# A change to a kernel

A Trainium2 kernel in raw Bass. Each change is traced through the code before it is run; then its result is given, and at the end why.

## The inputs

From the reference program:

~~~python
kernel_name = 'mk_gnn_resnorm_d4_gnn_r32_1d32cd'
~~~

The reference program's inputs, by name, type and shape:

~~~text
x: float32 [3125, 128]
src: int32 [50000]
dst: int32 [50000]
edge_attr_64: float32 [50000, 64]
edge_type_32: int32 [50000]
edge_type_8: int32 [50000]
edge_weight: float32 [50000]
node_type_16: int32 [3125]
L0_gnn_lin_neigh_w: float32 [3, 128, 128]
L0_gnn_lin_root_w: float32 [3, 128, 128]
L0_gnn_lin_root_b: float32 [3, 128]
L0_gnn_ln_w: float32 [3, 128]
L0_gnn_ln_b: float32 [3, 128]
L1_gnn_We1: float32 [64, 128]
L1_gnn_be1: float32 [128]
L1_gnn_We2: float32 [128, 128]
L1_gnn_be2: float32 [128]
L1_gnn_Wt: float32 [1, 128]
L1_gnn_bt: float32 [128]
L1_gnn_Wn1: float32 [256, 128]
L1_gnn_bn1: float32 [128]
L1_gnn_Wn2: float32 [128, 128]
L1_gnn_bn2: float32 [128]
L2_gnn_W1: float32 [8, 128, 128]
L2_gnn_Wl1: float32 [128, 128]
L2_gnn_b1: float32 [128]
L2_gnn_W2: float32 [8, 128, 128]
L2_gnn_Wl2: float32 [128, 128]
L2_gnn_b2: float32 [128]
L3_gnn_Wk: float32 [2, 16, 128, 128]
L3_gnn_Wq: float32 [2, 16, 128, 128]
L3_gnn_Wv: float32 [2, 16, 128, 128]
L3_gnn_Wa: float32 [2, 16, 128, 128]
L3_gnn_Watt: float32 [2, 8, 32, 16, 16]
L3_gnn_Wmsg: float32 [2, 8, 32, 16, 16]
L3_gnn_pri: float32 [2, 8, 32]
L3_gnn_skip: float32 [2, 16]
L3_gnn_ln_g: float32 [2, 128]
L3_gnn_ln_b: float32 [2, 128]
L3_gnn_ff_w: float32 [128, 128]
L3_gnn_ff_b: float32 [128]
~~~

## The kernel

This version passes the check below. Parts that the changes do not touch are left out, as marked.

~~~python
from contextlib import ExitStack
import concourse.bass as bass
from concourse import mybir
ALU = mybir.AluOpType
ACT = mybir.ActivationFunctionType
AX = mybir.AxisListType
F32 = mybir.dt.float32
I32 = mybir.dt.int32
ds = bass.ds
P = 128
N = 3125
E = 50000
H = 128
NB = -(-N // P)
NP = NB * P
LAST = N - (NB - 1) * P
BANKS = -(-NB // 4)
U = 16
HALF = U // 2
QUADS = U // 4
TILES = 4 * -(-E // (4 * P))
# ... lines 22 to 27 stand in the diff
CROWS = 125
CCOLS = E // CROWS
L0 = 3
R8 = 8
T32 = 32
NT = 16
HEADS = 8
HS = H // HEADS
EDIM = 64
CHUNKS = P // HEADS
GSTEPS = STEPS // CHUNKS
BIG = 1e30
EPS = 1e-5
STAGE = 4
class Signal:
    def __init__(self, sem):
        self.sem, self.base = sem, 0
    def at(self, count):
        return count + self.base
class Chain:
    def __init__(self, eng, mark):
        self.eng, self.mark, self.n = eng, mark, 0
    def __call__(self, inst):
        self.n += 1
        inst.then_inc(self.mark.sem, 1)
        self.eng.wait_ge(self.mark.sem, self.mark.at(self.n))
    def close(self):
        self.mark.base += self.n
def trips(eng, body, n=TRIPS):
    body(0, True)
    with eng.Fori(1, n) as i:
        body(i, False)
def span(k):
    return 512 * k, min(NP, 512 * k + 512), range(4 * k, min(NB, 4 * k + 4))
def build(nc, A, out):
    ctx = ExitStack()
    with ctx:
        def sb(name, shape, dt=F32):
            return ctx.enter_context(nc.sbuf_tensor(name, shape, dt))
        def signal(name):
            return Signal(ctx.enter_context(nc.semaphore(name)))
        def dram(name, shape, dt=F32):
            return nc.dram_tensor(name, shape, dt, kind="Internal").ap()
# ... lines 71 to 77 stand in the diff
        zeros = sb("zeros", [P, 512])
        ones = sb("ones", [P, P])
        shift = sb("shift", [P, 2, P])
        head_mask = sb("head_mask", [P, HEADS])
        blk4_i = sb("blk4_i", [P, ALL_QUADS], I32)
        tile_i = sb("tile_i", [P, STEPS], I32)
        src_s = sb("src_s", [P, STEPS])
        dl_s = sb("dl_s", [P, STEPS])
        t32_s = sb("t32_s", [P, STEPS])
        t8_s = sb("t8_s", [P, STEPS])
        w_s = sb("w_s", [P, STEPS])
# ... lines 89 to 92 left out
        Xn = sb("Xn", [P, NB, H])
        Lx = sb("Lx", [P, NB, H])
        XT = sb("XT", [P, NP])
        Hn = sb("Hn", [P, NB, H])
        HF = sb("HF", [P, NP])
        G = sb("G", [P, U, 2 * H])
# ... lines 99 to 101 left out
        wts = sb("wts", [P, 6, H])
        vecs = sb("vecs", [P, 16])
        bc = sb("bc", [P, 2, H])
        brow = sb("brow", [1, H])
        arena = sb("arena", [P, 24500])
        ps = ctx.enter_context(nc.psum_tensor("ps", [P, 8, 512], F32))
        acc, misc = ps[:, 0:7, :], ps[:, 7, :]
        accf = acc.rearrange("p a b -> p (a b)")
        acc_nodes = accf[:, 0:NP].rearrange("p (b f) -> p b f", f=H)
        loaded = signal("loaded")
# ... lines 112 to 122 left out
        turned = signal("turned")
        evac = signal("evac")
        made = signal("made")
        copied = signal("copied")
        mixed = signal("mixed")
        centred = signal("centred")
        squared = signal("squared")
        varied = signal("varied")
        rooted = signal("rooted")
        ring_in = [signal(f"ring_in{u}") for u in range(HALF)]
        ring_out = [signal(f"ring_out{u}") for u in range(U)]
        edge_out = [signal(f"edge_out{u}") for u in range(2)]
# ... lines 135 to 155 left out
        with nc.Block() as block:
            @block.gpsimd
            def _(pool):
                ch = Chain(pool, pdone)
                pool.memset(zeros[:, :], 0.0).then_inc(consts.sem, 1)
# ... lines 161 to 183 left out
                sp.dma_start(fields_w, A["edge_w"].rearrange("(c p) k -> p c k", c=TCH)).then_inc(stored.sem, 16)
# ... lines 185 to 189 left out
            def _(pe):
# ... lines 191 to 194 left out
                for f in range(5):
                    for c in range(TCH):
                        rows = fields_f[:, c, :, f] if f < 4 else fields_w[:, c, :]
                        mm = pe.matmul(acc[:, f, 0:STEPS], rows, select[:, c, :], start=(c == 0), stop=(c == TCH - 1))
# ... lines 199 to 267 left out
        loaded.base, stored.base, consts.base, made.base, turned.base, mixed.base, copied.base = 16, 64, 9, 1, 6, 1, 1
        def onehots(dve, weight, after=None):
# ... lines 270 to 288 left out
        def gathers(pool, tab, width, free=None):
# ... lines 290 to 325 left out
        def turn_nodes(pe, source, need):
            for k in range(BANKS):
                need(k)
                for b in span(k)[2]:
                    mm = pe.transpose(accf[:, b * P:(b + 1) * P],
                                      source[:, b, :] if len(source.shape) == 3 else source[:, b * P:(b + 1) * P], ident[:, :])
                mm.then_inc(turned.sem, 1)
        def normalise(ch, dve, src, dst):
            mean, var = red[:, 0, :], red[:, 1, :]
            def over(v):
                return v.unsqueeze(2).to_broadcast([P, NB, H])
            ch(dve.tensor_reduce(mean, src, AX.X, ALU.add))
            ch(dve.tensor_scalar(mean, mean, 1.0 / H, None, ALU.mult))
            dve.tensor_tensor(dst, src, over(mean), ALU.subtract).then_inc(centred.sem, 1)
            dve.wait_ge(squared.sem, squared.at(1))
            ch(dve.tensor_reduce(var, arena[:, 0:NP].rearrange("p (b f) -> p b f", f=H), AX.X, ALU.add))
            dve.tensor_scalar(var, var, 1.0 / H, EPS, ALU.mult, ALU.add).then_inc(varied.sem, 1)
            dve.wait_ge(rooted.sem, rooted.at(1))
            ch(dve.reciprocal(var, var))
            return dve.tensor_tensor(dst, dst, over(var), ALU.mult)
        def normalise_act(act, dst):
            act.wait_ge(centred.sem, centred.at(1))
            act.activation(arena[:, 0:NP], dst.rearrange("p b f -> p (b f)"), ACT.Square).then_inc(squared.sem, 1)
            act.wait_ge(varied.sem, varied.at(1))
            act.activation(red[:, 1, :], red[:, 1, :], ACT.Sqrt).then_inc(rooted.sem, 1)
# ... lines 351 to 356 left out
                def _(act):
                    normalise_act(act, Xn[:, :, :])
                @block.vector
                def _(dve):
                    ch = Chain(dve, vdone)
                    if prepare is not None:
                        prepare(ch, dve)
                    ch(normalise(ch, dve, Xn[:, :, :], Xn[:, :, :]))
                    ch.close()
            normalised()
        def load_phase_part(sp, loads):
            for dst_ap, src_ap in loads:
                sp.dma_start(dst_ap, src_ap).then_inc(loaded.sem, 16)
        def table_phase(src, scale=1.0, bias=0.0, loads=(), w=None, row=None, index=None):
            with nc.Block() as block:
                @block.sync
                def _(sp):
                    load_phase_part(sp, loads)
                    if w is not None:
                        sp.wait_ge(copied.sem, copied.at(BANKS))
                        sp.dma_start(table.rearrange("(b p) f -> p b f", p=P),
                                     HF[:, :].rearrange("p (b f) -> p b f", f=H)).then_inc(stored.sem, 16)
                        sp.wait_ge(stored.sem, stored.at(16))
                @block.tensor
                def _(pe):
                    turn_nodes(pe, src[:, :, :], lambda k: None)
                    if w is not None:
                        pe.wait_ge(loaded.sem, loaded.at(16 * len(loads)))
                        for k in range(BANKS):
                            a, b, blocks = span(k)
                            pe.wait_ge(evac.sem, evac.at(k + 1))
# ... lines 388 to 390 left out
                            for b in blocks:
                                mm = pe.matmul(accf[:, b * P:(b + 1) * P], XT[:, b * P:(b + 1) * P], w,
                                               start=(row is None), stop=True, skip_group_check=True)
                            mm.then_inc(made.sem, 1)
                @block.scalar
                def _(act):
                    act.wait_ge(loaded.sem, loaded.at(16 * len(loads)))
                    for k in range(BANKS):
                        a, b, _ = span(k)
                        act.wait_ge(turned.sem, turned.at(k + 1))
                        act.activation(XT[:, a:b], accf[:, a:b], ACT.Identity, scale=scale, bias=bias).then_inc(evac.sem, 1)
                @block.vector
                def _(dve):
                    ch = Chain(dve, vdone)
                    if index is not None:
                        ch(dve.scalar_tensor_tensor(w1_f, src_s[:, :], float(index[1]), index[0][:, :], ALU.mult, ALU.add))
                        ch(dve.tensor_copy(idx_s[:, :], w1_f))
                    if w is not None:
                        for k in range(BANKS):
                            a, b, _ = span(k)
                            dve.wait_ge(made.sem, made.at(k + 1))
                            dve.tensor_copy(HF[:, a:b], accf[:, a:b]).then_inc(copied.sem, 1)
                    ch.close()
            loaded.base += 16 * len(loads)
            turned.base += BANKS
            evac.base += BANKS
            if w is not None:
                made.base += BANKS
# ... lines 419 to 432 stand in the diff
                    if root is not None:
                        for b in range(NB):
                            pe.matmul(accf[:, b * P:(b + 1) * P], XT[:, b * P:(b + 1) * P], root, start=False, stop=False,
# ... lines 436 to 446 stand in the diff
                                pe.matmul(misc[:, ds(b, 1)], o, ones[:, 0:1], start=False, stop=False, skip_group_check=True)
                            mm = pe.matmul(accf[:, ds(b * P, P)], o, G[:, u, 0:H],
                                           start=False, stop=False, skip_group_check=True)
# ... lines 450 to 456 stand in the diff
            return ap.rearrange("(a f) -> a f", a=1)
        def over_nodes(ap):
# ... lines 459 to 464 stand in the diff
        for l in range(L0):
            loads += [(vecs[:, l:l + 1], col(A["L0_gnn_ln_w"][l])), (vecs[:, 3 + l:4 + l], col(A["L0_gnn_ln_b"][l]))]
        for l in range(L0):
            if l == 0:
# ... lines 469 to 475 stand in the diff
                    sp.dma_start(brow[:, :], one_row(A["L0_gnn_lin_root_b"][l])).then_inc(loaded.sem, 16)
                @block.scalar
                def _(act):
                    act.wait_ge(mixed.sem, mixed.at(1))
                    act.activation(Hn[:, :, :].rearrange("p b f -> p (b f)"), HF[:, :], ACT.Relu).then_inc(evac.sem, 1)
                    normalise_act(act, Hn[:, :, :])
                @block.tensor
                def _(pe):
                    pe.wait_ge(loaded.sem, loaded.at(16))
                    pe.wait_ge(copied.sem, copied.at(1))
                    fill_rows(pe, brow[:, :])
                    for b in range(NB):
                        mm = pe.matmul(accf[:, b * P:(b + 1) * P], XT[:, b * P:(b + 1) * P], wts[:, 3 + l, :], start=False,
                                       stop=True, skip_group_check=True)
                    mm.then_inc(made.sem, 1)
                @block.vector
                def _(dve):
                    ch = Chain(dve, vdone)
                    if l == 0:
                        ch(dve.tensor_scalar(rsum[:, :], misc[:, 0:NB], 1.0, None, ALU.max))
                        ch(dve.reciprocal(rsum[:, :], rsum[:, :]))
                    hf = HF[:, :].rearrange("p (b f) -> p b f", f=H)
                    dve.tensor_tensor(hf, acc_nodes, full(rsum[:, :]), ALU.mult).then_inc(copied.sem, 1)
                    dve.wait_ge(copied.sem, copied.at(1))
                    dve.wait_ge(made.sem, made.at(1))
                    dve.tensor_tensor(hf, hf, acc_nodes, ALU.add).then_inc(mixed.sem, 1)
                    dve.wait_ge(evac.sem, evac.at(1))
                    ch(normalise(ch, dve, Hn[:, :, :], Hn[:, :, :]))
                    if l == L0 - 1:
                        ch(dve.tensor_tensor(Hn[:, :, :], Hn[:, :, :], bc[:, 0:1, :].to_broadcast([P, NB, H]), ALU.mult))
                        ch(dve.tensor_tensor(Hn[:, :, :], Hn[:, :, :], bc[:, 1:2, :].to_broadcast([P, NB, H]), ALU.add))
                        ch(dve.tensor_tensor(Xn[:, :, :], Xn[:, :, :], Hn[:, :, :], ALU.add))
                    ch.close()
            loaded.base += 16
            for s in (evac, made, mixed, copied):
                s.base += 1
# ... lines 512 to 623 stand in the diff
            with nc.Block() as block:
                @block.gpsimd
                def _(pool):
                    gathers(pool, table, H)
                @block.sync
                def _(sp):
                    def body(i, first):
                        for u in range(U):
                            j = i * U + u
                            t = nc.values_load(tile_i[0:1, ds(j, 1)], engines=(sp.engine,), min_val=0, max_val=TILES - 1,
                                               skip_runtime_bounds_check_because="a tile number by construction")
                            if u % 4 == 0 and not (first and u < HALF):
                                sp.wait_ge(mixed.sem, mixed.at(i * QUADS + u // 4 - 1))
                            sp.dma_start(share[:, u % HALF, :], edge_part[ds(t, 1), :, :].rearrange("a e f -> (a e) f")).then_inc(ring_in[u % HALF].sem, 16)
                    trips(sp, body)
                @block.vector
                def _(dve):
                    def join(i, q, first):
                        n = i * QUADS + q
                        r = 4 * (q % 2)
                        for u in range(4 * q, 4 * q + 4):
                            dve.wait_ge(gathered[u].sem, gathered[u].at(16 * (i + 1)))
                            dve.wait_ge(ring_in[u % HALF].sem, ring_in[u % HALF].at(32 * i + 16 * (u // HALF) + 16))
                        if not (first and q < 2):
                            dve.wait_ge(evac.sem, evac.at(n - 1))
                        dve.tensor_tensor(hidden[:, r:r + 4, :], share[:, r:r + 4, :], G[:, 4 * q:4 * q + 4, 0:H], ALU.add).then_inc(mixed.sem, 1)
                    onehots(dve, None, join)
                @block.scalar
                def _(act):
                    def body(i, first):
                        for q in range(QUADS):
                            n = i * QUADS + q
                            r = 4 * (q % 2)
                            act.wait_ge(mixed.sem, mixed.at(n + 1))
                            if not (first and q < 2):
                                act.wait_ge(quad_done.sem, quad_done.at(n - 1))
                            act.activation(relu_h[:, r:r + 4, :], hidden[:, r:r + 4, :], ACT.Relu).then_inc(evac.sem, 1)
                    trips(act, body)
                @block.tensor
                def _(pe):
                    fill_rows(pe, None)
                    pe.matmul(misc[:, 0:NB], ident[:, :], zeros[:, 0:NB], start=True, stop=False, skip_group_check=True)
                    def body(i, first):
                        for u in range(U):
                            if u % 4 == 0:
                                blocks = quad_blocks(pe, i * QUADS + u // 4)
                                pe.wait_ge(onehot_ready.sem, onehot_ready.at(i * QUADS + u // 4 + 1))
                                pe.wait_ge(evac.sem, evac.at(i * QUADS + u // 4 + 1))
                            o, b = onehot[:, u % HALF, :], blocks[u % 4]
                            pe.matmul(misc[:, ds(b, 1)], o, ones[:, 0:1], start=False, stop=False, skip_group_check=True)
                            mm = pe.matmul(accf[:, ds(b * P, P)], relu_h[:, u % HALF, :], o,
                                           start=False, stop=False, skip_group_check=True)
                            if u % 4 == 3:
                                mm.then_inc(quad_done.sem, 1)
# ... lines 678 to 683 left out
            with nc.Block() as block:
                @block.scalar
                def _(act):
                    for k in range(BANKS):
                        a, b, _ = span(k)
                        act.activation(HF[:, a:b], accf[:, a:b], ACT.Copy).then_inc(evac.sem, 1)
                @block.tensor
                def _(pe):
                    for k in range(BANKS):
                        pe.wait_ge(evac.sem, evac.at(k + 1))
                        for b in span(k)[2]:
                            mm = pe.matmul(accf[:, b * P:(b + 1) * P], HF[:, b * P:(b + 1) * P], Wn2, start=True, stop=True)
                        mm.then_inc(made.sem, 1)
                @block.vector
                def _(dve):
# ... lines 699 to 703 left out
                    dve.wait_ge(made.sem, made.at(BANKS))
# ... lines 705 to 709 left out
        if STAGE >= 3:
# ... lines 711 to 714 left out
            def relation_table_phase(src, W, Wl_dram, b_dram):
                table_phase(src, loads=[(relw, W.rearrange("i r o -> i (r o)")), (Wl, Wl_dram), (brow[:, :], one_row(b_dram))],
                            index=(t8_s, R8))
                with nc.Block() as block:
                    @block.tensor
                    def _(pe):
                        for b in range(NB):
                            for c in range(2):
                                n = 2 * b + c
                                if n >= 8:
                                    pe.wait_ge((evac if c == 0 else copied).sem, (evac if c == 0 else copied).at(b - 3))
# ... lines 726 to 728 left out
                    def _(act):
                        for b in range(NB):
                            act.wait_ge(made.sem, made.at(2 * b + 1))
                            if b >= RING:
                                act.wait_ge(ring_out[b % RING].sem, ring_out[b % RING].at(16 * (b // RING)))
                            act.activation(rows8[:, b % RING, 0:512], ps[:, 2 * b % 8, :], ACT.Copy).then_inc(evac.sem, 1)
                    @block.vector
                    def _(dve):
                        for b in range(NB):
                            dve.wait_ge(made.sem, made.at(2 * b + 2))
                            if b >= RING:
                                dve.wait_ge(ring_out[b % RING].sem, ring_out[b % RING].at(16 * (b // RING)))
                            dve.tensor_copy(rows8[:, b % RING, 512:1024], ps[:, (2 * b + 1) % 8, :]).then_inc(copied.sem, 1)
# ... lines 742 to 759 left out
                def _(act):
                    act.activation(Hn[:, :, :].rearrange("p b f -> p (b f)"), accf[:, 0:NP], ACT.Relu)
# ... lines 762 to 764 left out
        if STAGE >= 4:
# ... lines 766 to 797 left out
            def typed_phase(W, src, dst, node_major):
                with nc.Block() as block:
# ... lines 800 to 802 left out
                        def body(i, first):
                            for r in range(2):
                                t = 2 * i + r
                                if not first:
                                    sp.wait_ge(made.sem, made.at(t - 1))
                                sp.dma_start(type_w[:, r, :], W[ds(t, 1), :, :].rearrange("a f o -> (a f) o")).then_inc(ring_in[r].sem, 16)
# ... lines 809 to 812 left out
                        def body(i, first):
                            for r in range(2):
                                t = 2 * i + r
                                if not first:
                                    dve.wait_ge(made.sem, made.at(t - 1))
                                dve.scalar_tensor_tensor(masked[:, r, :], types_bc, iota_row[:, ds(t, 1)], src,
                                                         ALU.is_equal, ALU.mult).then_inc(mixed.sem, 1)
                        trips(dve, body, NT // 2)
                    @block.tensor
                    def _(pe):
                        fill_rows(pe, None)
                        def body(i, first):
                            for r in range(2):
# ... lines 826 to 828 left out
                                if node_major:
                                    for b in range(NB):
                                        mm = pe.matmul(accf[:, b * P:(b + 1) * P], masked[:, r, b * P:(b + 1) * P], type_w[:, r, :],
                                                       start=False, stop=False, skip_group_check=True)
                                else:
                                    for k in range(BANKS):
                                        a, b, _ = span(k)
                                        mm = pe.matmul(accf[:, a:b], type_w[:, r, :], masked[:, r, a:b],
# ... lines 837 to 841 left out
                        def _(act):
                            act.wait_ge(made.sem, made.at(NT))
                            act.activation(dst, accf[:, 0:NP], ACT.Copy)
# ... lines 845 to 849 left out
            def key_value_table_phase(l):
                kT, vT = HF[:, :], Hn[:, :, :].rearrange("p b f -> p (b f)")
                with nc.Block() as block:
# ... lines 853 to 858 left out
                        def body(i, first):
                            for q in range(4):
                                sp.wait_ge(copied.sem, copied.at(4 * i + q + 1))
                                sp.dma_start(table32.rearrange("(n t) f -> n t f", t=T32)[ds(i * P, P), q * 8:(q + 1) * 8, :],
                                             rows32[:, q, :, :]).then_inc(ring_out[q].sem, 16)
# ... lines 864 to 868 left out
                        def body(i, first):
                            if not first:
                                pool.wait_ge(made.sem, made.at(4 * i))
                            pool.tensor_copy(node_cols[:, 0, :], kT[:, ds(i * P, P)]).then_inc(idx_ready.sem, 1)
                            if not first:
                                pool.wait_ge(turned.sem, turned.at(4 * i))
                            pool.tensor_copy(node_cols[:, 1, :], vT[:, ds(i * P, P)]).then_inc(go.sem, 1)
                        trips(pool, body, NB)
                    @block.tensor
                    def _(pe):
                        pe.wait_ge(centred.sem, centred.at(2))
                        def body(i, first):
                            for q in range(4):
# ... lines 882 to 887 left out
                                for c in range(2):
                                    mm = pe.matmul(ps[:, s + c, :], node_cols[:, 0, :],
# ... lines 890 to 895 left out
                                for c in range(2):
                                    mm = pe.matmul(ps[:, s + 2 + c, :], node_cols[:, 1, :],
# ... lines 898 to 939 left out
            def score_phase():
                with nc.Block() as block:
                    @block.gpsimd
                    def _(pool):
                        def free(pool, i, h):
                            pool.wait_ge(mixed.sem, mixed.at(i * QUADS - QUADS + 2 * h + 2))
                            for q in range(2 * h, 2 * h + 2):
                                pool.wait_ge(ring_out[q].sem, ring_out[q].at(16 * i))
                        gathers(pool, table32, 2 * H, free)
                    @block.sync
                    def _(sp):
                        def body(i, first):
                            for q in range(QUADS):
                                for u in range(4 * q, 4 * q + 4):
                                    sp.wait_ge(gathered[u].sem, gathered[u].at(16 * (i + 1)))
                                sp.dma_start(values[ds(i * U + 4 * q, 4), :, :].rearrange("a e f -> e a f"),
                                             G[:, 4 * q:4 * q + 4, H:2 * H]).then_inc(ring_out[q].sem, 16)
# ... lines 957 to 987 left out
                        def body(i, first):
                            for q in range(QUADS):
                                n = i * QUADS + q
                                act.wait_ge(quad_done.sem, quad_done.at(n + 1))
                                if not (first and q < 2):
                                    act.wait_ge(made.sem, made.at(n - 1))
                                act.activation(onehotT[:, q % 2, :], ps[:, q, :], ACT.Copy).then_inc(evac.sem, 1)
                        trips(act, body)
                    @block.tensor
                    def _(pe):
                        def turn(i, q, fresh):
# ... lines 999 to 1002 left out
                            for c in range(4):
                                mm = pe.transpose(ps[:, q, c * P:(c + 1) * P], onehot[:, 4 * (q % 2) + c, :], ident[:, :])
                            mm.then_inc(quad_done.sem, 1)
                        def query(i, q, fresh):
# ... lines 1007 to 1011 left out
                            for c, b in enumerate(blocks):
                                mm = pe.matmul(ps[:, 4 + q, c * P:(c + 1) * P], onehotT[:, q % 2, c * P:(c + 1) * P],
                                               Qn_flat[:, ds(b * P, P)], start=True, stop=True)
                            mm.then_inc(made.sem, 1)
                        def body(i, first):
                            for q in range(QUADS):
                                turn(i, q, first)
                                if not (first and q < 1):
                                    query(i if q >= 1 else i - 1, (q - 1) % QUADS, first)
# ... lines 1021 to 1030 left out
            def turn_steps(pe, t):
                for k in range(7):
                    for g in range(4 * k, min(GSTEPS, 4 * k + 4)):
                        mm = pe.transpose(accf[:, g * P:(g + 1) * P], t[:, g, :], ident[:, :])
# ... lines 1035 to 1120 left out
                    def _(act):
                        act.wait_ge(copied.sem, copied.at(3))
                        act.activation(scan_in, scan_in, ACT.Exp).then_inc(evac.sem, 1)
# ... lines 1124 to 1139 left out
            def message_phase():
                with nc.Block() as block:
                    @block.sync
                    def _(sp):
                        def body(i, first):
                            for q in range(QUADS):
                                if not first:
                                    sp.wait_ge(mixed.sem, mixed.at(i * QUADS + q - 3))
                                sp.dma_start(vals[:, 4 * q:4 * q + 4, :],
                                             values[ds(i * U + 4 * q, 4), :, :].rearrange("a e f -> e a f")).then_inc(ring_in[q].sem, 16)
# ... lines 1150 to 1161 left out
                    def _(pe):
                        fill_rows(pe, None)
                        pe.matmul(misc[:, 0:NB * HEADS], ident[:, :], zeros[:, 0:NB * HEADS], start=True, stop=False, skip_group_check=True)
                        def body(i, first):
                            for q in range(QUADS):
                                blocks = quad_blocks(pe, i * QUADS + q)
                                pe.wait_ge(mixed.sem, mixed.at(i * QUADS + q + 1))
                                for c, b in enumerate(blocks):
# ... lines 1170 to 1172 left out
                                    mm = pe.matmul(accf[:, ds(b * P, P)], o, msgs[:, 4 * (q % 2) + c, :],
                                                   start=False, stop=False, skip_group_check=True)
                                mm.then_inc(quad_done.sem, 1)
# ... lines 1176 to 1180 left out
            for l in range(2):
# ... lines 1182 to 1185 left out
                        def _(pool):
                            pool.tensor_copy(Lx[:, :, :], Xn[:, :, :])
# ... lines 1188 to 1209 left out
                with nc.Block() as block:
                    @block.sync
                    def _(sp):
                        sp.dma_start(skip_bc, over_nodes(A["L3_gnn_skip"][l])).then_inc(loaded.sem, 16)
                        sp.dma_start(types_n, A["node_type_rows"]).then_inc(loaded.sem, 16)
                        sp.dma_start(g_bc, over_nodes(A["L3_gnn_ln_g"][l])).then_inc(loaded.sem, 16)
                        sp.dma_start(b_bc, over_nodes(A["L3_gnn_ln_b"][l])).then_inc(loaded.sem, 16)
                    @block.scalar
                    def _(act):
                        act.activation(Hn[:, :, :].rearrange("p b f -> p (b f)"), accf[:, 0:NP], ACT.Sigmoid).then_inc(evac.sem, 1)
                        act.wait_ge(loaded.sem, loaded.at(64))
                        act.activation(skip_bc, skip_bc, ACT.Sigmoid).then_inc(evac.sem, 1)
                        normalise_act(act, Hn[:, :, :])
                    @block.vector
                    def _(dve):
                        ch = Chain(dve, vdone)
                        dve.wait_ge(loaded.sem, loaded.at(64))
                        dve.wait_ge(evac.sem, evac.at(2))
# ... lines 1228 to 1245 left out
                def _(pe):
                    fill_rows(pe, brow[:, :])
                    for b in range(NB):
                        pe.matmul(accf[:, b * P:(b + 1) * P], XT[:, b * P:(b + 1) * P], ff_w, start=False, stop=False, skip_group_check=True)
            residual_norm_phase(lambda ch, dve: ch(dve.tensor_tensor(Xn[:, :, :], Xn[:, :, :], acc_nodes, ALU.add)))
        with nc.Block() as block:
            @block.sync
            def _(sp):
                sp.dma_start(out[0:(NB - 1) * P, :].rearrange("(b p) f -> p b f", p=P), Xn[:, 0:NB - 1, :]).then_inc(stored.sem, 16)
                sp.dma_start(out[(NB - 1) * P:N, :], Xn[0:LAST, NB - 1, :]).then_inc(stored.sem, 16)
                sp.wait_ge(stored.sem, stored.at(32))
def kernel(**inputs):
    import numpy as np
    import concourse.bacc as bacc
    from concourse.bass_utils import run_bass_kernel_spmd
    a = {k: np.asarray(v) for k, v in inputs.items()}
    ints = np.stack([a["src"], a["dst"], a["edge_type_32"], a["edge_type_8"]], axis=1)
    pad = np.full((EP - E, 4), 0, ints.dtype)
    pad[:, 1] = -1
    attr = a["edge_attr_64"]
    types = np.concatenate([a["node_type_16"], np.zeros(NP - N, a["node_type_16"].dtype)])
    arrays = {
# ... lines 1268 to 1274 stand in the diff
        "L2_W1": np.ascontiguousarray(a["L2_gnn_W1"].transpose(1, 0, 2)),
        "L2_W2": np.ascontiguousarray(a["L2_gnn_W2"].transpose(1, 0, 2)),
        "L3_Watt": np.ascontiguousarray(a["L3_gnn_Watt"].transpose(0, 1, 3, 2, 4)).reshape(2, H, T32 * HS),
        "L3_Wmsg": np.ascontiguousarray(a["L3_gnn_Wmsg"].transpose(0, 1, 3, 2, 4)).reshape(2, H, T32 * HS),
    }
    used = set(_PLAIN_STAGE1) | (set(_PLAIN_STAGE2) if STAGE >= 2 else set()) | (set(_PLAIN_STAGE3) if STAGE >= 3 else set()) \
        | (set(_PLAIN_STAGE4) if STAGE >= 4 else set())
    for name in sorted(used):
        arrays[name] = a[name]
    nc = bacc.Bacc("TRN2", target_bir_lowering=False, num_devices=1)
    aps = {k: nc.dram_tensor(k, v.shape, mybir.dt.from_np(v.dtype), kind="ExternalInput").ap() for k, v in arrays.items()}
# ... lines 1286 to 1290 left out
_PLAIN_STAGE2 = ("L1_gnn_We1", "L1_gnn_be1", "L1_gnn_We2", "L1_gnn_be2", "L1_gnn_Wt", "L1_gnn_bt", "L1_gnn_Wn1", "L1_gnn_bn1",
# ... lines 1292 to 1295 left out
~~~

## The check

Each version is built for the chip and then run in the instruction-level simulator with its race detector on. The run must end, and the outputs must be finite and agree with the reference within bounds. A version can fail by a data race, a semaphore race, a deadlock, NaN or inf, wrong values, a read of memory that it has not written, or a refusal by the build. The simulator fills memory that was never written with NaN and refuses most reads of bytes that still belong to an earlier tile.

## Change 1, to the kernel above

~~~diff
--- before.py
+++ after.py
@@ -22,6 +22,7 @@
 STEPS = -(-(-(-E // P) + NB - 1) // U) * U
 TRIPS = STEPS // U
 ALL_QUADS = STEPS // 4
+SHARE_TILES = 2 * 2 * ALL_QUADS
 EP = TILES * P
 TCH = 4
 TROWS = TILES // TCH
@@ -71,7 +72,7 @@
         table = dram("table", [NP, H])
         table8 = dram("table8", [NP * R8, H])
         table32 = dram("table32", [NP * T32, 2 * H])
-        edge_part = dram("edge_part", [TILES, P, H])
+        edge_part = dram("edge_part", [SHARE_TILES, P, H])
         values = dram("values", [STEPS, P, H])
         ident = sb("ident", [P, P])
         iota_row = sb("iota_row", [P, P])
@@ -419,14 +420,16 @@
                 copied.base += BANKS
                 stored.base += 16
         w1_f = arena[:, 24000:24000 + STEPS]
-        def aggregate_phase(tab, weight, root=None, row=None, sums=None):
+        def aggregate_phase(tab, weight, root=None, row=None, sums=None, edges=None):
             with nc.Block() as block:
                 @block.gpsimd
                 def _(pool):
                     gathers(pool, tab, H)
                 @block.vector
                 def _(dve):
-                    onehots(dve, weight)
+                    onehots(dve, weight, edges.join if edges else None)
+                    if edges:
+                        edges.join_last(dve)
                 @block.tensor
                 def _(pe):
                     fill_rows(pe, row)
@@ -436,11 +439,17 @@
                                       skip_group_check=True)
                     if sums:
                         pe.matmul(misc[:, 0:NB], ident[:, :], zeros[:, 0:NB], start=True, stop=False, skip_group_check=True)
+                    if edges:
+                        pe.wait_ge(loaded.sem, loaded.at(16 * edges.LOADS))
                     def body(i, first):
                         for u in range(U):
                             if u % 4 == 0:
                                 blocks = quad_blocks(pe, i * QUADS + u // 4)
+                                if edges:
+                                    edges.hidden(pe, i, u // 4, first)
                                 pe.wait_ge(onehot_ready.sem, onehot_ready.at(i * QUADS + u // 4 + 1))
+                            if u % 4 == 2 and edges:
+                                edges.output(pe, i, u // 4, first)
                             pe.wait_ge(gathered[u].sem, gathered[u].at(16 * (i + 1)))
                             o, b = onehot[:, u % HALF, :], blocks[u % 4]
                             if sums:
@@ -450,7 +459,18 @@
                             if u % 4 == 3:
                                 mm.then_inc(quad_done.sem, 1)
                     trips(pe, body)
+                    if edges:
+                        edges.products_last(pe)
+                if edges:
+                    @block.sync
+                    def _(sp):
+                        edges.transfers(sp)
+                    @block.scalar
+                    def _(act):
+                        edges.activations(act)
             gather_pass_over()
+            if edges:
+                edges.over()
         def col(ap):
             return ap.rearrange("(p a) -> p a", a=1)
         def one_row(ap):
@@ -459,6 +479,133 @@
             return ap.partition_broadcast(P)
         def full(v):
             return v.unsqueeze(2).to_broadcast([P, NB, H])
+        class EdgeShare:
+            PAIR = 2 * P
+            LOADS = 7
+            half_a, half_b = misc[:, 0:PAIR], misc[:, PAIR:2 * PAIR]
+            attrT = arena[0:EDIM, 0:4 * PAIR].rearrange("p (r e) -> p r e", r=4)
+            ts_bc = arena[:, 1024:1024 + 4 * PAIR].rearrange("p (r e) -> p r e", r=4)
+            hid = arena[:, 2048:2048 + 2 * PAIR].rearrange("p (r e) -> p r e", r=2)
+            tw = arena[:, 2560:2560 + 2 * PAIR].rearrange("p (r e) -> p r e", r=2)
+            ef = arena[:, 3072:3072 + 2 * PAIR].rearrange("p (r e) -> p r e", r=2)
+            zout = arena[:, 3584:3584 + 2 * PAIR].rearrange("p (r e) -> p r e", r=2)
+            We2, Wn1b = arena[:, 4096:4224], arena[:, 4224:4352]
+            we1 = arena[0:EDIM, 4352:4480]
+            be1, be2, wt_c, bt_c = (vecs[:, 8 + r:9 + r] for r in range(4))
+            def __init__(self, part):
+                self.pair0 = part * ALL_QUADS
+            def load(self, sp, i, q, first):
+                n = i * QUADS + q
+                edge = (i * QUADS + (self.pair0 + q)) * self.PAIR
+                if not first:
+                    sp.wait_ge(made.sem, made.at(n - 3))
+                sp.dma_start(self.attrT[:, q, :], A["edge_attr_T"][:, ds(edge, self.PAIR)]).then_inc(ring_in[q].sem, 16)
+                if not first:
+                    sp.wait_ge(mixed.sem, mixed.at(n - 3))
+                sp.dma_start(self.ts_bc[:, q, :], A["edge_times"][ds(edge, self.PAIR)].partition_broadcast(P)).then_inc(ring_in[4 + q].sem, 16)
+            def store(self, sp, i, q):
+                sp.wait_ge(centred.sem, centred.at(i * QUADS + q + 1))
+                sp.dma_start(edge_part[ds((i * QUADS + (self.pair0 + q)) * 2, 2), :, :].rearrange("t e f -> e t f"),
+                             self.zout[:, q % 2, :].rearrange("p (t f) -> p t f", t=2)).then_inc(edge_out[q % 2].sem, 16)
+            def transfers(self, sp):
+                for dst_ap, src_ap in ((self.we1, A["L1_gnn_We1"]), (self.We2, A["L1_gnn_We2"]), (self.Wn1b, A["L1_gnn_Wn1"][H:2 * H, :]),
+                                       (self.be1, col(A["L1_gnn_be1"])), (self.be2, col(A["L1_gnn_be2"])),
+                                       (self.wt_c, A["L1_gnn_Wt"].rearrange("a f -> f a")), (self.bt_c, col(A["L1_gnn_bt"]))):
+                    sp.dma_start(dst_ap, src_ap).then_inc(loaded.sem, 16)
+                def body(i, first):
+                    for q in range(QUADS):
+                        self.load(sp, i, q, first)
+                        if q == 3:
+                            self.store(sp, i, 0)
+                        elif not first:
+                            self.store(sp, i - 1, q + 1)
+                trips(sp, body)
+                for q in range(1, QUADS):
+                    self.store(sp, TRIPS - 1, q)
+                for r in range(2):
+                    sp.wait_ge(edge_out[r].sem, edge_out[r].at(16 * (ALL_QUADS // 2)))
+            def second(self, pe, m, r):
+                pe.wait_ge(evac.sem, evac.at(m + 1))
+                pe.matmul(self.half_b, self.We2, self.hid[:, r, :], start=True, stop=True, skip_group_check=True).then_inc(turned.sem, 1)
+            def third(self, pe, m, r):
+                pe.wait_ge(copied.sem, copied.at(m + 1))
+                for c in range(2):
+                    mm = pe.matmul(self.half_a[:, c * P:(c + 1) * P], self.ef[:, r, c * P:(c + 1) * P], self.Wn1b, start=True, stop=True,
+                                   skip_group_check=True)
+                mm.then_inc(rooted.sem, 1)
+            def hidden(self, pe, i, q, first):
+                n = i * QUADS + q
+                if not (first and q < 3):
+                    pe.wait_ge(centred.sem, centred.at(n - 2))
+                if not (first and q < 1):
+                    if q == 2 and first:
+                        pe.wait_ge(squared.sem, squared.at(n - 1))
+                    elif q == 1 and first:
+                        pe.wait_ge(evac.sem, evac.at(n))
+                    self.second(pe, n - 1, (q + 1) % 2)
+                pe.wait_ge(ring_in[q].sem, ring_in[q].at(16 * (i + 1)))
+                pe.matmul(self.half_a, self.we1, self.attrT[:, q, :], start=True, stop=True, skip_group_check=True).then_inc(made.sem, 1)
+            def output(self, pe, i, q, first):
+                n = i * QUADS + q
+                if not (first and q < 2):
+                    pe.wait_ge(squared.sem, squared.at(n))
+                    self.third(pe, n - 2, q % 2)
+            def products_last(self, pe):
+                m = ALL_QUADS - 1
+                pe.wait_ge(centred.sem, centred.at(m - 1))
+                self.second(pe, m, m % 2)
+                pe.wait_ge(squared.sem, squared.at(m + 1))
+                self.third(pe, m - 1, (m - 1) % 2)
+                pe.wait_ge(centred.sem, centred.at(m))
+                self.third(pe, m, m % 2)
+            def take_b(self, act, m, r, used):
+                if used:
+                    act.wait_ge(rooted.sem, rooted.at(m - 1))
+                act.activation(self.ef[:, r, :], self.half_b, ACT.Identity, bias=self.be2).then_inc(squared.sem, 1)
+            def take_output(self, act, m, r, stores):
+                act.wait_ge(rooted.sem, rooted.at(m + 1))
+                if stores is not None:
+                    act.wait_ge(edge_out[r].sem, edge_out[r].at(stores))
+                act.activation(self.zout[:, r, :], self.half_a, ACT.Copy).then_inc(centred.sem, 1)
+            def activations(self, act):
+                act.wait_ge(loaded.sem, loaded.at(16 * self.LOADS))
+                def body(i, first):
+                    for q in range(QUADS):
+                        n = i * QUADS + q
+                        r = q % 2
+                        act.wait_ge(made.sem, made.at(n + 1))
+                        act.activation(self.hid[:, r, :], self.half_a, ACT.Relu, bias=self.be1).then_inc(evac.sem, 1)
+                        if not (first and q < 1):
+                            self.take_b(act, n - 1, (q + 1) % 2, not (first and q < 3))
+                        act.wait_ge(ring_in[4 + q].sem, ring_in[4 + q].at(16 * (i + 1)))
+                        if not (first and q < 2):
+                            act.wait_ge(copied.sem, copied.at(n - 1))
+                        act.activation(self.tw[:, r, :], self.ts_bc[:, q, :], ACT.Sigmoid, scale=self.wt_c, bias=self.bt_c).then_inc(mixed.sem, 1)
+                        if not (first and q < 2):
+                            self.take_output(act, n - 2, r, None if first and q < 4 else 32 * i + 16 * ((q - 2) // 2))
+                trips(act, body)
+                m = ALL_QUADS - 1
+                act.wait_ge(turned.sem, turned.at(m + 1))
+                self.take_b(act, m, m % 2, True)
+                for m in range(ALL_QUADS - 2, ALL_QUADS):
+                    self.take_output(act, m, m % 2, 16 * (m // 2))
+            def mix(self, dve, m, r):
+                dve.wait_ge(squared.sem, squared.at(m + 1))
+                dve.wait_ge(mixed.sem, mixed.at(m + 1))
+                dve.tensor_tensor(self.ef[:, r, :], self.ef[:, r, :], self.tw[:, r, :], ALU.mult).then_inc(copied.sem, 1)
+            def join(self, i, q, first):
+                if not (first and q < 1):
+                    self.mix(nc.vector, i * QUADS + q - 1, (q + 1) % 2)
+            def join_last(self, dve):
+                self.mix(dve, ALL_QUADS - 1, (ALL_QUADS - 1) % 2)
+            def over(self):
+                loaded.base += 16 * self.LOADS
+                for s in (made, evac, turned, copied, rooted, centred, squared, mixed):
+                    s.base += ALL_QUADS
+                for s in ring_in[0:8]:
+                    s.base += 16 * TRIPS
+                for s in edge_out:
+                    s.base += 16 * (ALL_QUADS // 2)
         loads = [(wts[:, 0:3, :], A["L0_neigh"].rearrange("l f o -> f l o")),
                  (wts[:, 3:6, :], A["L0_root"].rearrange("l f o -> f l o")),
                  (bc[:, 0, :], over_nodes(A["L0_gnn_ln_w"][L0 - 1])), (bc[:, 1, :], over_nodes(A["L0_gnn_ln_b"][L0 - 1]))]
@@ -469,7 +616,7 @@
                 table_phase(Xn, loads=loads, w=wts[:, 0, :])
             else:
                 table_phase(Hn, scale=vecs[:, l - 1:l], bias=vecs[:, 2 + l:3 + l], w=wts[:, l, :])
-            aggregate_phase(table, w_s, sums=(l == 0))
+            aggregate_phase(table, w_s, sums=(l == 0), edges=EdgeShare(l - 1) if l else None)
             with nc.Block() as block:
                 @block.sync
                 def _(sp):
@@ -512,112 +659,10 @@
             normalised()
         residual_norm_phase()
         if STAGE >= 2:
-            GROUP = 4 * P
-            GROUPS = TILES // 4
-            attrT = arena[0:EDIM, 0:2 * GROUP].rearrange("p (r e) -> p r e", r=2)
-            ts_bc = arena[:, 1024:1024 + 2 * GROUP].rearrange("p (r e) -> p r e", r=2)
-            hid = arena[:, 2048:2048 + 2 * GROUP].rearrange("p (r e) -> p r e", r=2)
-            tw = arena[:, 3072:3072 + 2 * GROUP].rearrange("p (r e) -> p r e", r=2)
-            ef = arena[:, 4096:4096 + 2 * GROUP].rearrange("p (r e) -> p r e", r=2)
-            zout = arena[:, 5120:5120 + 2 * GROUP].rearrange("p (r e) -> p r e", r=2)
-            we1 = arena[0:EDIM, 6144:6144 + H]
-            We2, Wn1a, Wn1b, Wn2 = (wts[:, r, :] for r in range(4))
-            be1, be2, wt_c, bt_c = (vecs[:, r:r + 1] for r in range(4))
-            loads = [(we1, A["L1_gnn_We1"]), (We2, A["L1_gnn_We2"]), (Wn1a, A["L1_gnn_Wn1"][0:H, :]),
-                     (Wn1b, A["L1_gnn_Wn1"][H:2 * H, :]), (Wn2, A["L1_gnn_Wn2"]), (be1, col(A["L1_gnn_be1"])),
-                     (be2, col(A["L1_gnn_be2"])), (wt_c, A["L1_gnn_Wt"].rearrange("a f -> f a")), (bt_c, col(A["L1_gnn_bt"])),
+            Wn1a, Wn2 = wts[:, 0, :], wts[:, 1, :]
+            loads = [(Wn1a, A["L1_gnn_Wn1"][0:H, :]), (Wn2, A["L1_gnn_Wn2"]),
                      (brow[:, :], one_row(A["L1_gnn_bn1"])), (bc[:, 0, :], over_nodes(A["L1_gnn_bn2"]))]
-            times = A["edge_w"].rearrange("t e -> (t e)")
-            with nc.Block() as block:
-                @block.sync
-                def _(sp):
-                    load_phase_part(sp, loads)
-                    def body(i, first):
-                        for r in range(2):
-                            g = i * 2 + r
-                            if not first:
-                                sp.wait_ge(made.sem, made.at(g - 1))
-                            sp.dma_start(attrT[:, r, :], A["edge_attr_T"][:, ds(g * GROUP, GROUP)]).then_inc(ring_in[r].sem, 16)
-                            if not first:
-                                sp.wait_ge(mixed.sem, mixed.at(g - 1))
-                            sp.dma_start(ts_bc[:, r, :], times[ds(g * GROUP, GROUP)].partition_broadcast(P)).then_inc(ring_in[2 + r].sem, 16)
-                    trips(sp, body, GROUPS // 2)
-                @block.tensor
-                def _(pe):
-                    pe.wait_ge(loaded.sem, loaded.at(16 * len(loads)))
-                    def body(i, first):
-                        for r in range(2):
-                            g = i * 2 + r
-                            pe.wait_ge(ring_in[r].sem, ring_in[r].at(16 * (i + 1)))
-                            if not first:
-                                pe.wait_ge(evac.sem, evac.at(g - 1))
-                            pe.matmul(ps[:, r, :], we1, attrT[:, r, :], start=True, stop=True).then_inc(made.sem, 1)
-                        for r in range(2):
-                            g = i * 2 + r
-                            pe.wait_ge(evac.sem, evac.at(g + 1))
-                            if not first:
-                                pe.wait_ge(copied.sem, copied.at(g - 1))
-                            pe.matmul(ps[:, 2 + r, :], We2, hid[:, r, :], start=True, stop=True).then_inc(turned.sem, 1)
-                        for r in range(2):
-                            g = i * 2 + r
-                            pe.wait_ge(copied.sem, copied.at(g + 1))
-                            if not first:
-                                pe.wait_ge(centred.sem, centred.at(g - 1))
-                            for c in range(4):
-                                mm = pe.matmul(ps[:, 4 + r, c * P:(c + 1) * P], ef[:, r, c * P:(c + 1) * P], Wn1b, start=True, stop=True)
-                            mm.then_inc(rooted.sem, 1)
-                    trips(pe, body, GROUPS // 2)
-                @block.scalar
-                def _(act):
-                    act.wait_ge(loaded.sem, loaded.at(16 * len(loads)))
-                    def body(i, first):
-                        for r in range(2):
-                            g = i * 2 + r
-                            act.wait_ge(made.sem, made.at(g + 1))
-                            if not first:
-                                act.wait_ge(turned.sem, turned.at(g - 1))
-                            act.activation(hid[:, r, :], ps[:, r, :], ACT.Relu, bias=be1).then_inc(evac.sem, 1)
-                        for r in range(2):
-                            g = i * 2 + r
-                            act.wait_ge(ring_in[2 + r].sem, ring_in[2 + r].at(16 * (i + 1)))
-                            if not first:
-                                act.wait_ge(copied.sem, copied.at(g - 1))
-                            act.activation(tw[:, r, :], ts_bc[:, r, :], ACT.Sigmoid, scale=wt_c, bias=bt_c).then_inc(mixed.sem, 1)
-                        for r in range(2):
-                            g = i * 2 + r
-                            act.wait_ge(rooted.sem, rooted.at(g + 1))
-                            if not first:
-                                act.wait_ge(edge_out[r].sem, edge_out[r].at(16 * i))
-                            act.activation(zout[:, r, :], ps[:, 4 + r, :], ACT.Copy).then_inc(centred.sem, 1)
-                    trips(act, body, GROUPS // 2)
-                @block.vector
-                def _(dve):
-                    def body(i, first):
-                        for r in range(2):
-                            g = i * 2 + r
-                            dve.wait_ge(turned.sem, turned.at(g + 1))
-                            dve.wait_ge(mixed.sem, mixed.at(g + 1))
-                            if not first:
-                                dve.wait_ge(rooted.sem, rooted.at(g - 1))
-                            dve.scalar_tensor_tensor(ef[:, r, :], ps[:, 2 + r, :], be2, tw[:, r, :], ALU.add, ALU.mult).then_inc(copied.sem, 1)
-                    trips(dve, body, GROUPS // 2)
-                @block.gpsimd
-                def _(pool):
-                    def body(i, first):
-                        for r in range(2):
-                            g = i * 2 + r
-                            pool.wait_ge(centred.sem, centred.at(g + 1))
-                            pool.dma_start(edge_part[ds(g * 4, 4), :, :].rearrange("t e f -> e t f"),
-                                           zout[:, r, :].rearrange("p (t f) -> p t f", t=4)).then_inc(edge_out[r].sem, 16)
-                    trips(pool, body, GROUPS // 2)
-                    for r in range(2):
-                        pool.wait_ge(edge_out[r].sem, edge_out[r].at(16 * (GROUPS // 2)))
-            loaded.base += 16 * len(loads)
-            for s in (made, evac, turned, copied, rooted, centred, mixed):
-                s.base += GROUPS
-            for s in ring_in[0:4] + edge_out:
-                s.base += 16 * (GROUPS // 2)
-            table_phase(Xn, w=Wn1a, row=brow[:, :])
+            table_phase(Xn, loads=loads, w=Wn1a, row=brow[:, :])
             share = arena[:, 0:HALF * H].rearrange("p (r f) -> p r f", r=HALF)
             hidden = arena[:, 2048:2048 + HALF * H].rearrange("p (r f) -> p r f", r=HALF)
             relu_h = arena[:, 4096:4096 + HALF * H].rearrange("p (r f) -> p r f", r=HALF)
@@ -1268,7 +1313,8 @@
         "x": a["x"], "dst": a["dst"],
         "edge_ints": np.ascontiguousarray(np.concatenate([ints, pad])).reshape(TILES, P * 4),
         "edge_w": np.concatenate([a["edge_weight"], np.zeros(EP - E, a["edge_weight"].dtype)]).reshape(TILES, P),
-        "edge_attr_T": np.ascontiguousarray(np.concatenate([attr, np.zeros((EP - E, EDIM), attr.dtype)]).T),
+        "edge_attr_T": np.ascontiguousarray(np.concatenate([attr, np.zeros((SHARE_TILES * P - E, EDIM), attr.dtype)]).T),
+        "edge_times": np.concatenate([a["edge_weight"], np.zeros(SHARE_TILES * P - E, a["edge_weight"].dtype)]),
         "node_type": types, "node_type_rows": np.ascontiguousarray(types.reshape(NB, P).T),
         "L0_neigh": np.ascontiguousarray(a["L0_gnn_lin_neigh_w"].transpose(0, 2, 1)),
         "L0_root": np.ascontiguousarray(a["L0_gnn_lin_root_w"].transpose(0, 2, 1)),
~~~

### Trace

1. The diff, hunk by hunk.
 - `SHARE_TILES` is added. It equals 416 with STEPS=416, TRIPS=26, ALL_QUADS=104, QUADS=4, TILES=392.
 - `edge_part` grows to 416 tiles.
 - `aggregate_phase` gains `edges`: a DVE `join` plus tail, PE `hidden`/`output`/`products_last`, new SP and ACT streams, then `edges.over()`.
 - `EdgeShare` is new. It touches `misc` (bank 7) as two 256-column halves, arena columns 0..4480, vecs 8..11, `ring_in[0:8]`, `edge_out`, and the semaphores made, evac, turned, copied, rooted, centred, squared, mixed, loaded.
 - Layers 1 and 2 pass `EdgeShare(l - 1)`.
 - The old edge block in stage 2 goes, and its remaining four loads move into `table_phase`.
 - Inputs: `edge_attr_T` is padded to 53248 edges and `edge_times` is added.

2. Indices and shapes. The last pair of part 1 is 25*4+(104+3)=207. Its edge offset is 52992, ending at 53248, and its tiles are 414..415 of 416. Part 0 covers pairs 0..103 and part 1 covers 104..207, so every tile number the later reader may load (0..391) is written. Operands: `we1` [64,128] with attrT [64,256] gives [128,256]; We2 with hid gives [128,256]; ef [128,128] with Wn1b gives [128 edges,128]. All outputs are fp32 within one bank. ACT reads PSUM and DVE touches only SBUF, so the operands are legal.

3. Arena and constants. attrT ends at 1024, ts_bc at 2048, hid 2560, tw 3072, ef 3584, zout 4096, We2 4224, Wn1b 4352, we1 4480: disjoint. `w1_f` is at 24000. The Square scratch `arena[:, 0:NP]` is used in the block after aggregation. Seven DMAs match LOADS=7; PE and ACT both wait for loaded.at(112) before use. The vecs columns printed for the layer norms are 0..5.

4. Can PE and ACT meet in bank 7? The Trainium skill's PSUM page says different columns of one bank still collide, and ACT reads count, so half_a and half_b must be treated as one resource.
 PE, quad n: wait centred(n-2), wait evac(n), second(n-1) to half_b, hidden n to half_a with made(n+1); at u=2, wait squared(n), copied(n-1), third(n-2) to half_a with rooted.
 ACT, quad n: wait made(n+1), Relu n from half_a, take_b(n-1) from half_b, Sigmoid from SBUF, wait rooted(n-1), take_output(n-2).
 Middle trip, n=10: centred(8) is take_output(7), the last bank read of ACT's quad 9. ACT's next bank read is Relu 10, behind made(11). PE writes only in between. After take_b(9), squared(10) frees PE; ACT's next bank read waits rooted(9), incremented by third(8). Ownership alternates.

5. `take_b` has no wait on turned in the loop: can it read half_b early? second(n-1) is issued before hidden n, and ACT has already waited made(n+1). The Trainium skill's TensorE page says MATMULs start and complete in program order, so made(n+1) covers second(n-1). After the loop no later hidden exists, and `turned.at(m + 1)` = 104 is waited explicitly. The strict ACT FIFO likewise makes squared(n) cover Relu n before third overwrites half_a.

6. First trip, where guards are dropped. n=0: hidden 0 only; ACT does Relu 0 and tw 0. n=1: PE waits evac(1), then second(0), hidden 1; ACT does Relu 1, take_b(0), tw 1. n=2: `squared.at(n - 1)`=1 covers take_b(0); second(1) needs evac(2); third(0) at u=2 waits squared(2) and copied(1). n=3: centred(1) is take_output(0), later than take_b(1). The missing centred waits are therefore replaced at each of the three quads.

7. SBUF slot reuse. take_b(m) writes ef[m%2] after rooted(m-1), meaning third(m-2) has read it. tw n waits copied(n-1), meaning mix(n-2). hid[n%2] was read by second(n-2), before made(n+1). attrT slot q reloads at made(n-3), after hidden n-4; ts_bc reloads at mixed(n-3), after tw n-4. mix reads ef after squared(m+1) and tw after mixed(m+1). All reuse has an explicit edge.

8. Stores. After load n, SP issues store n-3: q=0 stores the earlier trip's 1, and q=3 stores this trip's 0. The store waits centred(n-2). take_output(n-2) waits 32i+16*((q-2)//2), which is 16 times (m//2) for m=n-2; for m=4 (i=1,q=2) that is 32, both earlier even stores. A store on a semaphore cannot be issued until its slot's take_output saw the previous store, so no two in-flight stores share a count. SP's tail does 101, 102, 103 and waits 16*52 on each.

9. Deadlock? SP blocks on store n-3 before load n+1. That store needs third(n-3), in PE quad n-1, which needs loads only through n-1. DVE join n needs squared(n), which needs hidden n; hidden precedes PE's wait on onehot_ready(n+1), so it does not matter whether the unprinted `onehots` calls join before or after its signal. third(n-2) needs mix(n-2) from join n-1, not n. Tail: centred(102), second(103), take_b(103), third(102) with copied(103), take_output(102), third(103) with copied(104) from `join_last`, take_output(103). The chain ends.

10. Counts against bases. made, evac, mixed: 104 each. second covers 0..102 plus 103; third 0..101 plus 102, 103; mix 0..102 plus 103; the ACT takes also total 104. ring_in gets 16*26 each, edge_out 16*52. `over()` adds exactly these. Whether unprinted `gathers` or `onehots` lines use one of these semaphores cannot be seen; the printed aggregate code uses onehot_ready, quad_done and gathered.

11. Written bits: `start=True` in one half clears bits over bank 7, but every matmul there is a complete product with no later accumulation, and the data stay. `sums` uses misc only at l=0, when edges is None, and rsum is taken in the following block before layer 1.

12. Stage 2. Wn1a, Wn2, brow and bc arrive through `table_phase(Xn, loads=loads, ...)`, which waits loaded.at(64) on PE before the w products and advances loaded itself. The removed block's closing edge_out waits reappear in `transfers`. Class-body names resolve: `vecs`, `misc`, `arena` from the function, PAIR directly, and the generator uses only `vecs` and its own r.

13. The riskiest new access is ACT's take_b read of half_b beside PE's bank-7 writes. It closes by `act.wait_ge(made.sem, made.at(n + 1))` one way and `pe.wait_ge(squared.sem, squared.at(n))` with the centred wait the other. No fault was found in the printed lines; the remaining doubt lies in left-out helpers. The forecast is that the version passes.

Verdict before the run: it passes the check (chance of passing: 83 in 100).

### Result

The version passed the check.

## Why change 1 passed

A near version failed with a data race:

~~~text
PsumBankConflict: PSUM bank conflict (core 0): Activation READ(ps) and the earlier PE WRITE(ps) both use PSUM bank 7, partitions 0-31, and nothing orders them: the earlier instruction is PE instruction #1006 and engine Activation is only synchronized with PE instructions through #1001.
Prior Instruction I-1924 :  PE Matmult wait:S[ring_in1]>=16 out=[dt.float32@ps_set+3584:[[4096, 128], [1, 256]]] in=[dt.float32@arena_set+256:[[24500, 64], [1, 256]], dt.float32@arena_set+4352:[[24500, 64], [1, 128]]] start_tensor_calc=True stop_tensor_calc=True tile_size=(64, 128) tile_position=(0, 0)  update:S[made]++1
[cut]
~~~

From that version to this one (the hunks that bear on the fault; 3 others are left out):

~~~diff
--- before.py
+++ after.py
@@ -536,28 +536,35 @@
             def hidden(self, pe, i, q, first):
                 n = i * QUADS + q
-                pe.wait_ge(ring_in[q].sem, ring_in[q].at(16 * (i + 1)))
                 if not (first and q < 3):
                     pe.wait_ge(centred.sem, centred.at(n - 2))
+                if not (first and q < 1):
+                    if q == 2 and first:
+                        pe.wait_ge(squared.sem, squared.at(n - 1))
+                    elif q == 1 and first:
+                        pe.wait_ge(evac.sem, evac.at(n))
+                    self.second(pe, n - 1, (q + 1) % 2)
+                pe.wait_ge(ring_in[q].sem, ring_in[q].at(16 * (i + 1)))
                 pe.matmul(self.half_a, self.we1, self.attrT[:, q, :], start=True, stop=True, skip_group_check=True).then_inc(made.sem, 1)
-                if not (first and q < 1):
-                    if not (first and q < 2):
-                        pe.wait_ge(copied.sem, copied.at(n - 1))
-                    self.second(pe, n - 1, (q + 1) % 2)
             def output(self, pe, i, q, first):
                 n = i * QUADS + q
                 if not (first and q < 2):
-                    pe.wait_ge(evac.sem, evac.at(n + 1))
+                    pe.wait_ge(squared.sem, squared.at(n))
                     self.third(pe, n - 2, q % 2)
             def products_last(self, pe):
                 m = ALL_QUADS - 1
-                pe.wait_ge(copied.sem, copied.at(m))
+                pe.wait_ge(centred.sem, centred.at(m - 1))
                 self.second(pe, m, m % 2)
+                pe.wait_ge(squared.sem, squared.at(m + 1))
                 self.third(pe, m - 1, (m - 1) % 2)
                 pe.wait_ge(centred.sem, centred.at(m))
                 self.third(pe, m, m % 2)
-            def copy_out(self, act, m, r, out_count):
+            def take_b(self, act, m, r, used):
+                if used:
+                    act.wait_ge(rooted.sem, rooted.at(m - 1))
+                act.activation(self.ef[:, r, :], self.half_b, ACT.Identity, bias=self.be2).then_inc(squared.sem, 1)
+            def take_output(self, act, m, r, stores):
                 act.wait_ge(rooted.sem, rooted.at(m + 1))
-                if out_count is not None:
-                    act.wait_ge(edge_out[r].sem, edge_out[r].at(out_count))
+                if stores is not None:
+                    act.wait_ge(edge_out[r].sem, edge_out[r].at(stores))
                 act.activation(self.zout[:, r, :], self.half_a, ACT.Copy).then_inc(centred.sem, 1)
             def activations(self, act):
~~~

The easiest place to break is the start of the stream in bank 7. The Trainium skill's PSUM page says two engines on one bank × quadrant collide even at disjoint columns, reads included, so ACT's reads and PE's writes must alternate. `centred.at(n - 2)` gives that order, but `if not (first and q < 3)` drops it for the first three quads.

In the near version `hidden` for quad 1 waited only on `ring_in` before writing `half_a`. The message shows that matmul: PE #1006, waiting on ring_in1, output at offset 3584 (7 × 512, bank 7), input at arena 256. Activation is synchronized only through PE #1001. Four printed aggregation matmuls lie between two `hidden` calls, so #1001 is likely `hidden` of quad 0, and the unnamed reader likely Relu 0, released by `made.at(1)`.

Now `second` stands before that matmul and brings `pe.wait_ge(evac.sem, evac.at(m + 1))`: `evac.at(1)` at quad 1, `evac.at(2)` at quad 2. The added `elif` wait repeats the first. `squared.at(n - 1)` covers `take_b(0)` before quad 2 writes `half_b`. Later, `squared.at(n)`, `centred`, `made` and `rooted` alternate the owners. The near fault could also collide on trn2 by that page, if the two accesses overlap in time (not run).

The trace in hindsight. The forecast was right. Step 6 decided it, with step 4: quad 1 waits `evac(1)` before any write to bank 7, the exact edge that the near version lacked. One false phrase stands in step 6: centred waits "replaced at each of the three quads". Quad 0 gets no replacement, since `if not (first and q < 1)` skips the whole branch; only quads 1 and 2 do, and quad 0 has no earlier edge product for ACT to read. The other counts recompute: pair 207 ending at edge 53248, 104 per compute semaphore, 16*52 on each store semaphore. Step 10 left open whether unprinted `gathers` or `onehots` use these semaphores, and step 9 where `onehots` calls `join`; the pass shows only that neither breaks the simulator's checks.

To carry over. When a software pipeline shares one PSUM bank between PE and ACT and drops its steady-state wait on the first trips, check for each of those quads which other wait orders ACT's last read before PE's next write.
